# A change to a kernel

A Trainium2 kernel in raw Bass. Each change is traced through the code before it is run; then its result is given, and at the end why.

## The inputs

From the reference program:

~~~python
kernel_name = 'mk_perceiver_d1_seqx_r8_0be8db'
~~~

The reference program's inputs, by name, type and shape:

~~~text
x: float32 [1, 64, 512]
ctx_4096: float32 [1, 6272, 512]
L0_xattn_Wq: float32 [512, 4096]
L0_xattn_bq: float32 [4096]
L0_xattn_Wkv: float32 [512, 2048]
L0_xattn_bkv: float32 [2048]
L0_xattn_Wo: float32 [4096, 512]
L0_xattn_bo: float32 [512]
L0_attn_codes_attn: int32 [4, 512, 512]
L0_attn_scales_attn: float32 [4, 512, 8]
L0_attn_codes_gu: int32 [2, 1792, 512]
L0_attn_scales_gu: float32 [2, 1792, 8]
L0_attn_codes_down: int32 [512, 1792]
L0_attn_scales_down: float32 [512, 28]
L0_attn_lora_A_h: float32 [6, 16, 512]
L0_attn_lora_A_down: float32 [16, 1792]
L0_attn_lora_B_attn: float32 [4, 512, 16]
L0_attn_lora_B_gu: float32 [2, 1792, 16]
L0_attn_lora_B_down: float32 [512, 16]
L0_ffn_W_base: float32 [512, 512]
L0_ffn_b_base: float32 [512]
L0_ffn_enc0: float32 [32, 512]
L0_ffn_enc1: float32 [8, 512]
L0_ffn_coefs0: float32 [3, 512, 32]
L0_ffn_coefs1: float32 [3, 512, 8]
L0_ffn_mask0: bool [3, 512, 32]
L0_ffn_mask1: bool [3, 512, 8]
~~~

## The kernel

This version passes the check below. Parts that the changes do not touch are left out, as marked.

~~~python
from contextlib import ExitStack
import numpy as np
import concourse.bass as bass
from concourse import mybir
ALU = mybir.AluOpType
ACT = mybir.ActivationFunctionType
AX_X = mybir.AxisListType.X
F32 = mybir.dt.float32
F32R = mybir.dt.float32r
I32 = mybir.dt.int32
U16 = mybir.dt.uint16
U8 = mybir.dt.uint8
BF16 = mybir.dt.bfloat16
P = 128
HID = 512
KT = HID // P
TOK = 64
KEYS = 6272
D = 128
NKV = 8
G = 4
NH = NKV * G
ROWS = G * TOK
RT = ROWS // P
CT = 7
CHUNK = CT * P
NCH = KEYS // CHUNK
HALF = CHUNK // 2
SCALE = float(1.0 / np.sqrt(D))
FFN = 1792
FT = FFN // P
RANK = 16
R0, R1, NEXP = 32, 8, 3
RR = R0 + R1
# ... lines 35 to 39 left out
TW = 512
# ... lines 41 to 47 left out
GU_COLS = 2 * FFN // TW
GU_TILES = KT * GU_COLS
NT = ATT_TILES + GU_TILES + FT
EXTRA = NT - NCH * NKV
PIECE = CHUNK // 4
# ... lines 53 to 57 left out
    nc.tensor.matmul(out, hi, rhi, start=start, stop=False)
    nc.tensor.matmul(out, hi, rlo, start=False, stop=False)
    return nc.tensor.matmul(out, lo, rhi, start=False, stop=stop)
def wait_apart(eng, sem, value, passed):
    eng.wait_ge(sem, value)
    eng.sem_inc(passed, 1)
def perceiver_block(nc, x, ctx_t, wq, bq, wkv, bk, bv, wo, bo, codes, scales, lora_a, lora_a_down, lora_b,
                    lora_b_down, w_base, b_base, enc, coefs, mask, fourier, ident_in, out):
    with ExitStack() as top:
        def sem(name):
            return top.enter_context(nc.semaphore(name))
        where = {}
        def sb(stack, name, shape, dt):
            handle = stack.enter_context(nc.sbuf_tensor(name, shape, dt))
            where[name] = nc.sbuf_base - 4 * int(np.prod(shape[1:]))
# ... lines 73 to 75 left out
        weights = nc.dram_tensor("expanded_weights", [NT - EXTRA, P, TW], F32).ap()
        four_dram = nc.dram_tensor("folded_fourier", [RR, HID], F32).ap()
        ident = sb(top, "ident", [P, P], F32)
# ... lines 79 to 85 left out
        q_hi = sb(phase1, "q_hi", [P, NKV, ROWS], F32R)
        q_lo = sb(phase1, "q_lo", [P, NKV, ROWS], F32R)
        bk_sb = sb(phase1, "bk_sb", [P, NKV], F32)
        even_hi = sb(phase1, "ctx_even_hi", [P, KT, CHUNK], F32R)
        even_lo = sb(phase1, "ctx_even_lo", [P, KT, CHUNK], F32R)
        prologue(nc, ctx_t, x, wq, bq, wkv, bk, bv, coefs, mask, fourier, ident_in, ident, acc, denom, mins,
                 bv_sb, bk_sb, four_dram, wkv_hi, wkv_lo, q_hi, q_lo, even_hi, even_lo, sem, sb, psum)
        attention_and_tail(nc, ctx_t, codes, scales, weights, wo, bo, lora_a, lora_a_down, lora_b, lora_b_down, w_base,
                           b_base, enc, out, x, four_dram, ident, acc, denom, mins, bk_sb, bv_sb, wkv_hi, wkv_lo,
                           q_hi, q_lo, even_hi, even_lo, where, sem, sb, psum)
        phase1.close()
def prologue(nc, ctx_t, x, wq, bq, wkv, bk, bv, coefs, mask, fourier, ident_in, ident, acc, denom, mins, bv_sb,
             bk_sb, four_dram, wkv_hi, wkv_lo, q_hi, q_lo, ctx_hi, ctx_lo, sem, sb, psum):
    STAGES = 3
    WQ_SLOTS = 4
    NG = NH // 8
    CTX_LOADS = KT // 2
    with ExitStack() as st:
        x_sb = sb(st, "x_in_sb", [TOK, HID], F32)
        w_four = sb(st, "w_four_out", [RR, HID], F32)
        xhat = sb(st, "xhat0", [TOK, HID], F32)
        stats = sb(st, "stats0", [TOK, 6], F32)
        mv = sb(st, "mv0", [TOK, 4], F32)
# ... lines 109 to 130 left out
        def staged(n):
            slot = n % STAGES
# ... lines 133 to 140 left out
        def _(sp):
            sp.dma_start(x_sb[:], x).then_inc(x_in, 16)
            sp.dma_start(ident[:], ident_in).then_inc(x_in, 16)
            for g in range(NG * 2):
                if g == 2:
                    for dst, src in ((bq_sb, bq), (bk_sb, bk), (bv_sb, bv)):
                        sp.dma_start(dst[:], src).then_inc(vecs_in, 16)
                if g >= WQ_SLOTS:
                    sp.wait_ge(q_psum, g - WQ_SLOTS + 1)
                sp.dma_start(wq_sb[:, g % WQ_SLOTS], wq[:, :, g * TW:(g + 1) * TW]).then_inc(
                    wq_in[g % WQ_SLOTS], 16)
            sp.wait_ge(folded_out, 1)
            sp.dma_start(four_dram, w_four[:]).then_inc(four_stored, 16)
            sp.wait_ge(four_stored, 16)
        @block.scalar
        def _(act):
            def load(n):
                src, place, _, _ = staged(n)
                act.dma_start(place, src).then_inc(stage_in[n % STAGES], 16)
            load(0)
            act.wait_ge(var_ready, 1)
            nc.scalar.activation(mv[:, 3:4], mv[:, 2:3], ACT.Sqrt).then_inc(std_ready, 1)
# ... lines 163 to 172 left out
        def _(pool):
            pool.dma_start(co[:], coefs).then_inc(coef_in, 16)
            pool.dma_start(mk[:], mask).then_inc(coef_in, 16)
            pool.dma_start(four[:], fourier).then_inc(four_in, 16)
# ... lines 177 to 179 left out
            nc.gpsimd.tensor_tensor(cm[:], cm[:], co[:], ALU.mult).then_inc(masked, 1)
            pool.wait_ge(masked, 2)
            nc.gpsimd.tensor_tensor(ws[:], cm[:, :, 0, :], cm[:, :, 1, :], ALU.add).then_inc(masked, 1)
            pool.wait_ge(masked, 3)
            nc.gpsimd.tensor_tensor(ws[:], ws[:], cm[:, :, 2, :], ALU.add).then_inc(summed, 1)
# ... lines 185 to 188 left out
        def _(dve):
            dve.wait_ge(x_in, 32)
            nc.vector.bn_stats(stats[:], x_sb[:]).then_inc(ln_step, 1)
            dve.wait_ge(ln_step, 1)
            nc.vector.bn_aggr(mv[:, 0:2], stats[:]).then_inc(ln_step, 1)
            dve.wait_ge(ln_step, 2)
            nc.vector.tensor_scalar(mv[:, 2:3], mv[:, 1:2], EPS, None, ALU.add).then_inc(var_ready, 1)
            dve.wait_ge(std_ready, 1)
            nc.vector.reciprocal(mv[:, 2:3], mv[:, 3:4]).then_inc(ln_step, 1)
            dve.wait_ge(ln_step, 3)
            nc.vector.tensor_scalar(xhat[:], x_sb[:], mv[:, 0:1], mv[:, 2:3], ALU.subtract,
                                    ALU.mult).then_inc(xhat_ready, 1)
# ... lines 201 to 207 left out
            def finish_queries(g):
                dve.wait_ge(q_psum, 2 * g + 2)
                heads = q_f[:, g % 2].rearrange("p (h t) -> p h t", h=8)
                nc.vector.tensor_tensor(heads, p_q[:, g % 2].rearrange("p (h t) -> p h t", h=8),
                                        bq_sb[:, 8 * g:8 * g + 8].unsqueeze(2).broadcast_to([P, 8, TOK]),
                                        ALU.add).then_inc(q_biased, 1)
# ... lines 214 to 216 left out
                nc.vector.tensor_copy(q_hi[:, two], q3).then_inc(q_rounded, 1)
                dve.wait_ge(q_rounded, g + 1)
                nc.vector.tensor_tensor(q_lo[:, two], q3, q_hi[:, two].bitcast(F32), ALU.subtract)
            for n in range(LOADS):
# ... lines 221 to 223 left out
                if n == 0:
                    dve.wait_ge(folded, 1)
                    nc.vector.tensor_scalar(w_four[:], p_w[:], 0.5, None, ALU.mult).then_inc(folded_out, 1)
            finish_queries(NG - 1)
        @block.tensor
        def _(pe):
# ... lines 230 to 239 left out
            for g in range(2 * NG):
# ... lines 241 to 243 left out
                for h in range(4):
                    col = (g % 2) * 4 * TOK + h * TOK
                    for k in range(KT):
                        m = nc.tensor.matmul(p_q[:, (g // 2) % 2, col:col + TOK],
                                             wq_sb[:, g % WQ_SLOTS, k, h * D:(h + 1) * D], xt[:, k, :],
                                             start=(k == 0), stop=(k == KT - 1))
                m.then_inc(q_psum, 1)
def attention_and_tail(nc, ctx_t, codes, scales, weights, wo, bo, lora_a, lora_a_down, lora_b, lora_b_down, w_base,
                       b_base, enc, out, x, four_dram, ident, acc, denom, mins, bk_sb, bv_sb, wkv_hi, wkv_lo,
                       q_hi, q_lo, even_hi, even_lo, where, sem, sb, psum):
    with ExitStack() as st:
        ctx_st = sb(st, "ctx_st", [P, PIECE], F32)
        ctx_hi = [even_hi, sb(st, "ctx_odd_hi", [P, KT, CHUNK], F32R)]
        ctx_lo = [even_lo, sb(st, "ctx_odd_lo", [P, KT, CHUNK], F32R)]
        v_hi = sb(st, "v_hi", [P, CT, 2 * D], F32R)
        v_lo = sb(st, "v_lo", [P, CT, 2 * D], F32R)
        k_hi = sb(st, "k_hi", [P, CHUNK], F32R)
# ... lines 261 to 264 left out
        o_t = sb(st, "o_t", [P, ROWS], F32)
# ... lines 266 to 275 left out
        p_t = psum(st, "p_t", [P, 2, 512])
# ... lines 277 to 279 left out
        kv_psum, kv_rounded, kv_split = sem("kv_psum"), sem("kv_rounded"), sem("kv_split")
# ... lines 281 to 290 left out
        NB = NCH * NKV
# ... lines 292 to 295 left out
        def k_use(s, h, c):
            return 2 + KV_USES * (4 * s + h // 2) + CT + 2 * (h % 2) + c
# ... lines 298 to 301 left out
        RING_ODD = 6
        WB = RING_ODD + 4 * (NKV // 2)
        WO_SLOTS = NH // 2
        SLOTS = (NH + NT - EXTRA) // 2
        ITEMS = SLOTS + KT // 2
        GU_FIRST = ATT_TILES
        GU_PAIRS = GU_COLS // 2
        GU_STEPS = GU_PAIRS + 1
# ... lines 310 to 315 stand in the diff
            return nc.alloc_sbuf_tensor_at(name, shape, F32, offset=where[place] + skip)
        ring_odd = over("ring_odd", [P, RING_ODD, 2, TW], "ctx_odd_hi")
        extra = over("extra_tiles", [P, EXTRA, TW], "ctx_odd_hi", RING_ODD * 2 * TW * 4)
        ring_hi = over("ring_hi", [P, KT, 2 * NKV * D], "wkv_hi")
        ring_lo = over("ring_lo", [P, KT, 2 * NKV * D], "wkv_lo")
        def place_in_turn(place, tensors):
            got, skip = [], 0
            for name, shape in tensors:
                got.append(over(name, shape, place, skip))
                skip += -(-4 * int(np.prod(shape[1:])) // 32) * 32
# ... lines 326 to 347 stand in the diff
        w_in = [sem(f"w_in{i}") for i in range(WB)]
        w_used, small_in, late_in = sem("w_used"), sem("small_in"), sem("late_in")
        rows_in, gated_in = sem("rows_in"), sem("gated_in")
        denom_summed, inverted, divided = sem("denom_summed"), sem("inverted"), sem("divided")
        attn_turned, attn_t = sem("attn_turned"), sem("attn_t")
# ... lines 353 to 359 stand in the diff
        def tile_quarters(n):
            m = n % WB
            if m < RING_ODD:
                return ring_odd[:, m].rearrange("p t (b c) -> p (t b) c", b=2)
            pair, which = divmod(m - RING_ODD, 4)
            slab = ring_hi if which % 2 == 0 else ring_lo
            first = (which // 2 * NKV + 2 * pair) * D
            return slab[:, :, first:first + 2 * D]
        def tile_of(n, j):
            return tile_quarters(n)[:, 2 * j:2 * j + 2]
        def as_quarters(bank):
            return bank.rearrange("p (b c) -> p b c", b=2)
        def tile_number(n, j):
            tile = 2 * n - NH
            pair, k = divmod((tile - GU_FIRST) // 2, KT)
# ... lines 375 to 383 left out
        def step(name):
            if name not in names:
                names[name] = sem(name)
            return names[name]
        block = st.enter_context(nc.Block())
        @block.sync
        def _(sp):
            def load_ctx(s, piece, first=False):
                if not first:
                    sp.wait_ge(ctx_split, PIECES * (s - 1) + piece)
                k, q = piece // 4, piece % 4
                sp.dma_start(ctx_st[:], ctx_t[s, k, :, q * PIECE:(q + 1) * PIECE]).then_inc(ctx_in, 16)
            def codes_of(n, first=False):
                if not first:
                    sp.wait_ge(code_narrow, n)
                sp.dma_start(code[:], codes[n]).then_inc(code_in, 16)
            def scales_of(n, first=False):
                if not first:
                    sp.wait_ge(scaled, n)
                for b in range(2):
                    sp.dma_start(scale[b * QBLK:(b + 1) * QBLK, :],
                                 scales[n, b].partition_broadcast(QBLK)).then_inc(scale_in, 16)
            def load_slot(n):
                if n >= WB:
                    old = n - WB
                    if old in SUMMED:
                        sp.wait_ge(step("qkv_summed"), max(1, old - SUMMED[0] - KT + 1))
                    else:
                        sp.wait_ge(w_used, old + 1 if old < SUMMED[0] else old + 1 - len(SUMMED))
                if WO_SLOTS <= n < SLOTS:
                    sp.wait_ge(weight_out, 16 * (tile_number(n, 1) + 1))
                for j in range(2):
                    sp.dma_start(tile_of(n, j), as_quarters(tile_source(n, j))).then_inc(w_in[n % WB], 16)
# ... lines 417 to 422 stand in the diff
            def chunk(s, last):
                piece = 0
                for pair in range(NKV // 2):
                    n = NKV * s + 2 * pair
                    start = n == 0
                    def load(q):
                        if not last and q < PAIR_PIECES[pair]:
                            load_ctx(s + 1, piece + q, start and q == 0)
                    end = last and pair == NKV // 2 - 1
                    load(0)
                    codes_of(n + 2)
# ... lines 434 to 453 stand in the diff
                            sp.dma_start(dst, src).then_inc(small_in, 16)
# ... lines 455 to 475 stand in the diff
                load_slot(slot)
            sp.wait_ge(step("final"), 1)
            sp.dma_start(out, res[:]).then_inc(step("stored"), 16)
            sp.wait_ge(step("stored"), 16)
        @block.gpsimd
        def _(pool):
# ... lines 482 to 493 left out
            def line(j, slot):
                nc.gpsimd.tensor_scalar(slots[:, slot, :], code16[:], LINES[j][0], LINES[j][1], ALU.mult,
                                        ALU.add).then_inc(pool_lines, 1)
            def first_lines(n, first=False):
# ... lines 498 to 502 left out
                if not first:
                    wait_apart(pool, weight_out, 16 * min(n, NB), pool_passed)
# ... lines 505 to 508 left out
            def join(n):
# ... lines 510 to 514 left out
                nc.gpsimd.tensor_tensor(place, slots[:, 0, :], scale[:], ALU.mult).then_inc(scaled, 1)
            def add_rowsum(i, h):
                wait_apart(pool, alpha_ready, i + 1, pool_passed)
                nc.gpsimd.tensor_tensor(denom[:, h, :], denom[:, h, :], alpha[:, h % 4, :], ALU.mult).then_inc(
# ... lines 519 to 521 left out
                nc.gpsimd.tensor_tensor(denom[:, h, :], denom[:, h, :], rowsum[:, h % 4, :], ALU.add).then_inc(
# ... lines 523 to 528 left out
            def chunk(s, par, last):
                piece = 0
                for pair in range(NKV // 2):
# ... lines 532 to 535 left out
                    end = last and pair == NKV // 2 - 1
# ... lines 537 to 544 left out
                    last_line(n + 1)
                    narrow(n + 2)
                    split(3)
                    add_rowsum(n + 1, 2 * pair + 1)
# ... lines 549 to 554 stand in the diff
                    piece += PAIR_PIECES[pair]
            chunk(0, 0, False)
            for s2 in range(0, NCH // 2 - 1):
                chunk(2 * s2 + 1, 1, False)
                chunk(2 * s2 + 2, 0, False)
            chunk(NCH - 2, 1, False)
            chunk(NCH - 1, 0, True)
# ... lines 562 to 568 left out
        def _(pe):
            def project_keys(bank, half, h, c, k):
# ... lines 571 to 575 left out
                if k == KT - 1:
                    m.then_inc(kv_psum, 1)
# ... lines 578 to 586 left out
            def turn_probs(i, c, skip):
# ... lines 588 to 591 left out
                for t in range(2 * c, min(2 * c + 2, CT)):
                    for r in range(RT):
                        col = (t % 2) * ROWS + r * P
                        m = nc.tensor.transpose(p_t[:, c % 2, col:col + P], probs[:, r, t * P:(t + 1) * P], ident[:])
                m.then_inc(pt_psum, 1)
            def scores(i, h, kuse, static):
                for c in range(2):
                    pe.wait_ge(kv_split, kuse + c + 1)
                    for r in range(RT):
                        bank = p_s[:, r, 0:HALF] if c == 0 else p_kv[:, k_bank((h - 1) % NKV, r), 0:HALF]
# ... lines 602 to 607 left out
            def values(s, h, half):
                for t in range(CT):
# ... lines 610 to 618 left out
                    m.then_inc(kv_psum, 1)
            def prev_values(s, h):
                i = NKV * s + h - 1
                hp = (h - 1) % NKV
                pair = 4 * s + h // 2 - (1 if h % 2 == 0 else 0)
                pe.wait_ge(pt_split, 4 * i + 4)
                pe.wait_ge(kv_split, 2 + KV_USES * pair + CT)
                if not static_first(i):
                    pe.wait_ge(o_out, i)
                d = slice((hp % 2) * D, (hp % 2 + 1) * D)
                for t in range(CT):
                    m = split_matmuls(nc, p_o[:, 0:ROWS], v_hi[:, t, d], v_lo[:, t, d], pt_hi[:, t], pt_lo[:, t],
                                      start=(t == 0), stop=(t == CT - 1))
# ... lines 632 to 643 stand in the diff
                for k in range(KT):
                    m = nc.tensor.transpose(dst[:, k * TOK:(k + 1) * TOK], src[:, k * P:(k + 1) * P],
                                            ident[0:TOK, 0:TOK])
                m.then_inc(step(f"{name}_turned"), 1)
            def into_rank(dst, lhs, rhs, name):
                for k in range(len(lhs)):
                    m = nc.tensor.matmul(dst, lhs[k], rhs[k], start=(k == 0), stop=(k == len(lhs) - 1))
                m.then_inc(step(name), 1)
            wo_psum, qkv_psum, down_psum = pb[WO_BANK], pb[QKV_BANK], pb[DOWN_BANK]
            def turn_attention(h):
                pe.wait_ge(divided, h + 1)
                if h >= 2:
                    pe.wait_ge(attn_t, h - 1)
# ... lines 657 to 662 stand in the diff
                    stream(wo_psum, [ot[:, h, (g + j) * TOK:(g + j + 1) * TOK] for j in range(2)], h + g == 0,
                           h == NKV - 1 and g == G - 2)
            def block_work(s, h, half, first, last):
                i = NKV * s + h
                first = first and h == 0
                last = last and h == NKV - 1
                kuse = 0 if first else k_use(s, h, 0) - 2 - (CT if h % 2 == 0 else 0)
# ... lines 670 to 672 left out
                if last:
                    pe.wait_ge(scores_out, 4 * NB)
# ... lines 675 to 690 left out
                pe.wait_ge(kv_split, k_use(s, h, 0) - 1)
# ... lines 692 to 697 left out
                pe.wait_ge(kv_split, k_use(s, h, 1) - 1)
# ... lines 699 to 728 left out
            turn("z", z, pb[TURN_BANK])
            pe.wait_ge(small_in, 16 * len(smalls))
            pe.wait_ge(step("z_t"), 1)
            into_rank(pb[RANK_BANK][0:3 * RANK, 0:TOK], [la[:, k, 0:3 * RANK] for k in range(KT)],
                      [zt[:, k] for k in range(KT)], "low_qkv")
# ... lines 734 to 760 stand in the diff
                    pe.wait_ge(step("h_t"), c - 1)
                for j in range(2 if c < GU_PAIRS else 1):
                    m = nc.tensor.transpose(pb[c % 2][:, j * P:(j + 1) * P], gate[:, c % 2, 4, j * P:(j + 1) * P],
                                            ident[:])
                m.then_inc(step("h_turned"), 1)
            def gated_pair(c):
                bank = pb[GU_BANKS[c % 2]]
                if c == 0:
                    pe.wait_ge(gated_in, 16 * len(gateds))
                if c >= 2:
                    pe.wait_ge(step("h_ready"), c - 1)
                for k in range(KT):
                    stream(bank, [yts[k], yts[k]], k == 0)
                pe.wait_ge(step("e_gu"), 1)
# ... lines 775 to 782 stand in the diff
                pe.wait_ge(step("h_ready"), GU_PAIRS - 1)
                for k in range(KT):
                    if k % 2 == 0:
                        n = used[0]
                        used[0] += 1
                        pe.wait_ge(w_in[n % WB], 32 * (n // WB + 1))
                    tile = tile_of(n, k % 2)
                    for i in range(2):
                        m = nc.tensor.matmul(bank[HALVES[i], 0:2 * P].rearrange("p (j c) -> p j c", j=2), yts[k],
                                             tile[:, :, i * P:(i + 1) * P], start=(k == 0), stop=False)
                    if k % 2 == 1:
                        m.then_inc(w_used, 1)
# ... lines 795 to 802 stand in the diff
                    m = nc.tensor.matmul(pb[RANK_BANK][0:RANK, 0:TOK], lad[:, t], ht[:, t], start=(t == 0),
                                         stop=(t == FT - 1))
                return m
            for c in range(GU_PAIRS):
                gated_pair(c)
                if c >= 1:
# ... lines 809 to 815 stand in the diff
                if n == 2:
                    turn_gated(GU_PAIRS)
            low_down(0, FT - EXTRA)
            pe.wait_ge(step("h_t"), GU_STEPS)
            low_down(FT - EXTRA, FT).then_inc(step("low_d"), 1)
            pe.wait_ge(scaled, NT)
            for e in range(EXTRA):
# ... lines 823 to 830 stand in the diff
            into_rank(pb[RANK_BANK][0:RR, 0:TOK], [en[:, k] for k in range(KT)], [z2t[:, k] for k in range(KT)],
                      "low_f")
            for n in range(KT // 2):
                stream(wo_psum, [z2t[:, 2 * n + j] for j in range(2)], n == 0, upper_done=(n == KT // 2 - 1))
            pe.wait_ge(step("e_f"), 1)
            nc.tensor.matmul(wo_psum[LOWER, :], e_f[:], w_four[:], start=False, stop=True).then_inc(step("f_psum"), 1)
        @block.scalar
        def _(act):
            def round_kv(use, dst, src, bias=None):
                act.wait_ge(kv_psum, use + 1)
                nc.scalar.activation(dst, src, ACT.Identity, bias=0.0 if bias is None else bias).then_inc(kv_rounded, 1)
# ... lines 842 to 850 left out
            def output_out(i):
                act.wait_ge(o_psum, i + 1)
                nc.scalar.activation(o_t[:], p_o[:, 0:ROWS], ACT.Copy).then_inc(o_out, 1)
            def round_ctx(s, h, par, q, last):
# ... lines 855 to 859 left out
                nc.scalar.activation(ctx_hi[1 - par][:, piece // 4, keys], ctx_st[:], ACT.Copy).then_inc(ctx_rounded, 1)
# ... lines 861 to 869 left out
            def root(n):
                act.wait_ge(step(f"variance{n}"), 1)
                nc.scalar.activation(mv[:, n, 3:4], mv[:, n, 2:3], ACT.Sqrt).then_inc(step(f"deviation{n}"), 1)
            def divide(h):
                act.wait_ge(inverted, h + 1)
                act.wait_ge(ot_added, (NCH - 1) * NKV + h + 1)
# ... lines 876 to 949 left out
        def _(dve):
            def split_kv(use, dst, src, hi, bias=None):
                dve.wait_ge(kv_rounded, use + 1)
                if bias is None:
                    nc.vector.tensor_tensor(dst, src, hi.bitcast(F32), ALU.subtract).then_inc(kv_split, 1)
# ... lines 955 to 975 left out
            def score_stats(i, h, half):
                now = 0 if half else 3
                for c in range(2):
                    for r in range(RT):
                        bank = p_s[:, r, 0:HALF] if c == 0 else p_kv[:, k_bank((h - 1) % NKV, r), 0:HALF]
# ... lines 981 to 990 left out
            def larger(slot, other):
                nc.vector.tensor_tensor(slots[:, slot, :], slots[:, slot, :], slots[:, other, :], ALU.max).then_inc(merged, 1)
# ... lines 993 to 1015 left out
            def invert(h):
                dve.wait_ge(denom_summed, (NCH - 1) * NKV + h + 1)
                nc.vector.reciprocal(denom[:, h, :], denom[:, h, :]).then_inc(inverted, 1)
            def attention_t(h):
                dve.wait_ge(attn_turned, h + 1)
                nc.vector.tensor_scalar(ot[:, h, :], pb[h % 2][:, 0:ROWS], bv_sb[:, h:h + 1], None,
                                        ALU.add).then_inc(attn_t, 1)
# ... lines 1023 to 1025 left out
            def sum_q_k(n):
                q, k = WO_SLOTS + n, WO_SLOTS + pairs + n
                for p in (q, k):
                    dve.wait_ge(w_in[p % WB], 32 * (p // WB + 1))
                nc.vector.tensor_tensor(sum_quarters(n), tile_quarters(q), tile_quarters(k),
                                        ALU.add).then_inc(step("q_k_summed"), 1)
            def sum_v(n):
                p = WO_SLOTS + 2 * pairs + n
                dst = sum_quarters(n)
                dve.wait_ge(step("q_k_summed"), n + 1)
                dve.wait_ge(w_in[p % WB], 32 * (p // WB + 1))
                nc.vector.tensor_tensor(dst, dst, tile_quarters(p), ALU.add).then_inc(step("qkv_summed"), 1)
            def add_halves(dst, bank, other, name):
                nc.vector.tensor_tensor(dst[:], bank[UPPER, :], other[:], ALU.add).then_inc(step(name), 1)
                dve.wait_ge(step(name), 1)
            def norm(n, rows, dst, meanwhile=None):
                dve.wait_ge(step(f"rows{n}"), 1)
                nc.vector.bn_stats(stats[:, n], rows).then_inc(step(f"moments{n}"), 1)
                dve.wait_ge(step(f"moments{n}"), 1)
                nc.vector.bn_aggr(mv[:, n, 0:2], stats[:, n]).then_inc(step(f"mean{n}"), 1)
                dve.wait_ge(step(f"mean{n}"), 1)
                nc.vector.tensor_scalar(mv[:, n, 2:3], mv[:, n, 1:2], EPS, None, ALU.add).then_inc(step(f"variance{n}"), 1)
# ... lines 1048 to 1050 left out
                nc.vector.reciprocal(mv[:, n, 2:3], mv[:, n, 3:4]).then_inc(step(f"inverse{n}"), 1)
                dve.wait_ge(step(f"inverse{n}"), 1)
                nc.vector.tensor_scalar(dst, rows, mv[:, n, 0:1], mv[:, n, 2:3], ALU.subtract,
                                        ALU.mult).then_inc(step(f"normed{n}"), 1)
            def turned(name, dst, bank):
                dve.wait_ge(step(f"{name}_turned"), 1)
                nc.vector.tensor_copy(dst[:], bank[:, 0:KT * TOK].rearrange("p (k t) -> p k t", k=KT)).then_inc(
# ... lines 1058 to 1124 left out
            dve.wait_ge(step("x_bo"), 1)
            dve.wait_ge(w_used, WO_SLOTS)
            add_halves(xa, pb[WO_BANK], x_bo, "wo_upper_added")
            nc.vector.tensor_tensor(xa[:], pb[WO_BANK][LOWER, :], xa[:], ALU.add).then_inc(step("rows0"), 1)
            norm(0, xa[:], z[:])
            turned("z", zt, pb[TURN_BANK])
            merge(NB, 0)
            dve.wait_ge(step("low_qkv"), 1)
# ... lines 1133 to 1157 stand in the diff
                dve.wait_ge(step("h_turned"), c + 1)
                bank = pb[c % 2]
                if c < GU_PAIRS:
                    for j in range(2):
                        m = nc.vector.tensor_copy(
                            ht[:, 4 * c:4 * c + 4, :].rearrange("p (i j) t -> p j i t", j=2)[:, j],
                            bank[:, j * P:(j + 1) * P].rearrange("p (i t) -> p i t", i=2))
# ... lines 1165 to 1168 left out
            for c in range(GU_STEPS):
                bank = pb[GU_BANKS[c % 2]]
                w = 2 * P if c < GU_PAIRS else P
                dve.wait_ge(step("exp_gate"), c + 1)
                nc.vector.tensor_scalar(gate[:, c % 2, 1, 0:w], gate[:, c % 2, 0, 0:w], 1.0, None, ALU.add).then_inc(
# ... lines 1174 to 1177 left out
                nc.vector.tensor_tensor(gate[:, c % 2, 3, 0:w], gate[:, c % 2, 2, 0:w], bank[:, 0:w],
                                        ALU.mult).then_inc(step("silu"), 1)
# ... lines 1180 to 1182 left out
                nc.vector.tensor_tensor(gate[:, c % 2, 4, 0:w], gate[:, c % 2, 3, 0:w], bank[:, w:2 * w],
                                        ALU.mult).then_inc(step("h_ready"), 1)
                if c == 0:
                    merge(NB + 1, 4)
                    merge(NB + 1, 5)
                else:
# ... lines 1189 to 1195 stand in the diff
            dve.wait_ge(step("d_psum"), 1)
            nc.vector.tensor_tensor(xb[:], pb[DOWN_BANK][LOWER, :], xb[:], ALU.add).then_inc(step("rows1"), 1)
            norm(1, xb[:], z2[:])
            dve.wait_ge(late_in, 16 * len(late))
            nc.vector.tensor_tensor(sums[:], xb[:], bb_sb[:], ALU.add).then_inc(step("with_bb"), 1)
            turned("z2", z2t, pb[TURN_BANK])
            dve.wait_ge(step("low_f"), 1)
            nc.vector.tensor_copy(e_f[:], pb[RANK_BANK][0:RR, 0:TOK]).then_inc(step("e_f"), 1)
            dve.wait_ge(step("with_bb"), 1)
            dve.wait_ge(w_used, ITEMS - len(SUMMED))
            add_halves(res, pb[WO_BANK], sums, "res_upper")
            dve.wait_ge(step("f_psum"), 1)
            nc.vector.tensor_tensor(res[:], pb[WO_BANK][LOWER, :], res[:], ALU.add).then_inc(step("final"), 1)
# ... lines 1209 to 1217 left out
def kernel(**inputs):
# ... lines 1219 to 1223 left out
    def k_tiles(m):
        return m.reshape(-1, P, m.shape[1]).transpose(1, 0, 2)
    def weight_tiles(m):
        o, i = m.shape
        return m.T.reshape(i // P, P, o // TW, TW).transpose(0, 2, 1, 3).reshape(-1, P, TW)
    def scale_tiles(m):
        o, b = m.shape
        return m.T.reshape(b // 2, 2, o // TW, TW).transpose(0, 2, 1, 3).reshape(-1, 2, TW)
    def all_tiles(f, att, gate_up, down):
# ... lines 1233 to 1243 stand in the diff
        "x": a["x"].reshape(TOK, HID),
        "ctx_t": a["ctx_4096"].reshape(NCH, CHUNK, KT, P).transpose(0, 2, 3, 1),
        "wq": k_tiles(a["L0_xattn_Wq"]),
        "bq": a["L0_xattn_bq"].reshape(NH, D).T,
        "wkv": k_tiles(a["L0_xattn_Wkv"]),
        "bk": a["L0_xattn_bkv"][:NKV * D].reshape(NKV, D).T,
        "bv": a["L0_xattn_bkv"][NKV * D:].reshape(NKV, D).T,
        "wo": a["L0_xattn_Wo"].reshape(NH, D, HID),
# ... lines 1252 to 1258 stand in the diff
        "w_base": k_tiles(a["L0_ffn_W_base"].T),
        "b_base": a["L0_ffn_b_base"],
        "enc": k_tiles(_np.concatenate([a["L0_ffn_enc0"], a["L0_ffn_enc1"]], 0).T),
        "coefs": coefs.transpose(1, 0, 2).reshape(KT, P, NEXP, RR).transpose(1, 0, 2, 3),
        "mask": mask.transpose(1, 0, 2).reshape(KT, P, NEXP, RR).transpose(1, 0, 2, 3),
        "fourier": k_tiles(fourier_matrix(HID)),
        "ident": _np.eye(P, dtype=_np.float32),
# ... lines 1266 to 1276 left out
~~~

## The check

Each version is built for the chip and then run in the instruction-level simulator with its race detector on. The run must end, and the outputs must be finite and agree with the reference within bounds. A version can fail by a data race, a semaphore race, a deadlock, NaN or inf, wrong values, a read of memory that it has not written, or a refusal by the build. The simulator fills memory that was never written with NaN and refuses most reads of bytes that still belong to an earlier tile.

## Change 1, to the kernel above

~~~diff
--- before.py
+++ after.py
@@ -310,6 +310,7 @@
         LAST = GU_COLS - 1
         UPPER = slice(TOK, 2 * TOK)
         LOWER = slice(0, TOK)
+        AHEAD = ((0, 3), (3, 6), (6, 9), (9, 12), (12, 14), (14, 16), (16, 18), (18, 22))
         SUMMED = range(WO_SLOTS, WO_SLOTS + 3 * KT // 2)
         LAST_I = NB - 1
         def over(name, shape, place, skip=0):
@@ -326,22 +327,22 @@
             return got
         row = [TOK, HID]
         turned_rows = [P, KT, TOK]
-        ot, qkv_sum, x_sb, bo_sb, x_bo, la, lb_qkv, lb_o, e_qkv = place_in_turn("ctx_even_hi", (
+        ot, qkv_sum, x_sb, bo_sb, x_bo, la, lb_qkv, lb_o = place_in_turn("ctx_even_hi", (
             ("ot", [P, NKV, ROWS]), ("qkv_sum", [P, KT, TW]), ("x_sb", row), ("bo_sb", row), ("x_bo", row),
-            ("la", [P, KT, 6 * RANK]), ("lb_qkv", [3 * RANK, HID]), ("lb_o", [RANK, HID]),
-            ("e_qkv", [3 * RANK, TOK])))
-        lb_gu, lad, en, e_f = place_in_turn("q_hi", (
-            ("lb_gu", [RANK, 2, FFN]), ("lad", [P, FT, RANK]), ("en", [P, KT, RR]), ("e_f", [RR, TOK])))
-        xa, z, av, zt = place_in_turn("k_hi", (("xa", row), ("z", row), ("av", row), ("zt", turned_rows)))
+            ("la", [P, KT, 7 * RANK]), ("lb_qkv", [3 * RANK, HID]), ("lb_o", [RANK, HID])))
+        lb_gu, lad, en, e_f, e_qkv, e_gu = place_in_turn("q_hi", (
+            ("lb_gu", [3 * RANK, FFN]), ("lad", [P, FT, RANK]), ("en", [P, KT, RR]), ("e_f", [RR, TOK]),
+            ("e_qkv", [3 * RANK, TOK]), ("e_gu", [3 * RANK, TOK])))
+        xa, z, halves, zt = place_in_turn("k_hi", (("xa", row), ("z", row), ("halves", [P, HID]), ("zt", turned_rows)))
         y, y_xa, xb, z2, sums, res, at, yt = place_in_turn("v_hi", (
             ("y", row), ("y_xa", row), ("xb", row), ("z2", row), ("sums", row), ("res", row),
             ("at", turned_rows), ("yt", turned_rows)))
         gate, ht = place_in_turn("pt_hi", (("gate", [P, 2, 5, 2 * P]), ("ht", [P, FT, TOK])))
         bb_sb, lb_d, w_four, z2t = place_in_turn("probs", (
             ("bb_sb", row), ("lb_d", [RANK, HID]), ("w_four", [RR, HID]), ("z2t", turned_rows)))
-        e_small, = place_in_turn("o_t", (("e_small", [RANK, 4, TOK]),))
-        stats, mv, spare = place_in_turn("ctx_st", (
-            ("stats", [TOK, 2, 6]), ("mv", [TOK, 2, 4]), ("spare", [P, 8])))
+        e_small, = place_in_turn("o_t", (("e_small", [RANK, 2, TOK]),))
+        stats, mv, spare, two_idents = place_in_turn("ctx_st", (
+            ("stats", [TOK, 2, 6]), ("mv", [TOK, 2, 4]), ("spare", [P, 8]), ("two_idents", [P, TOK])))
         pb = [p_kv[:, 0], p_kv[:, 1], p_s[:, 0], p_s[:, 1], p_t[:, 0], p_t[:, 1], p_o[:], p_ot[:]]
         WO_BANK, TURN_BANK, RANK_BANK, QKV_BANK, DOWN_BANK = 2, 3, 4, 5, 7
         GU_BANKS = (5, 6)
@@ -353,7 +354,7 @@
         rows = [(bo_sb[:], bo.partition_broadcast(TOK)), (x_sb[:], x)]
         smalls = [(la[:], lora_a), (lb_qkv[:], lora_b[0:3 * RANK, 0:HID]),
                   (lb_o[:], lora_b[3 * RANK:4 * RANK, 0:HID])]
-        gateds = [(lb_gu[:, 0, :], lora_b[4 * RANK:5 * RANK, :]), (lb_gu[:, 1, :], lora_b[5 * RANK:6 * RANK, :]),
+        gateds = [(lb_gu[:], lora_b[4 * RANK:7 * RANK, :]),
                   (lad[:], lora_a_down), (en[:], enc)]
         late = [(lb_d[:], lora_b_down), (bb_sb[:], b_base.partition_broadcast(TOK)), (w_four[:], four_dram)]
         names = {}
@@ -417,6 +418,15 @@
             def tile_out(n):
                 sp.wait_ge(scaled, n + 1)
                 sp.dma_start(weights[n], slots[:, 3, :]).then_inc(weight_out, 16)
+            def ring_slots(h):
+                first, end = AHEAD[h]
+                freed = (end - 1 - RING_ODD) // 4
+                if freed < 0:
+                    sp.wait_ge(kv_psum, k_use(NCH - 2, NKV - 2, 1) + 1)
+                else:
+                    sp.wait_ge(kv_psum, k_use(NCH - 1, 2 * freed, 1) + 1)
+                for n in range(first, end):
+                    load_slot(n)
             codes_of(0, True)
             scales_of(0, True)
             codes_of(1)
@@ -434,20 +444,15 @@
                     load(1)
                     tile_out(n)
                     scales_of(n + 1)
+                    if last:
+                        ring_slots(2 * pair)
                     load(2)
                     load(3)
                     if not end:
                         codes_of(n + 3)
                     load(4)
-                    if last and pair == 0:
-                        sp.wait_ge(kv_psum, k_use(s - 1, NKV - 2, 1) + 1)
-                        for slot in range(RING_ODD):
-                            load_slot(slot)
-                    if last:
-                        sp.wait_ge(kv_psum, k_use(s, 2 * pair, 1) + 1)
-                        for slot in range(RING_ODD + 4 * pair, RING_ODD + 4 * pair + 4):
-                            load_slot(slot)
                     if end:
+                        ring_slots(2 * pair + 1)
                         for dst, src in rows:
                             sp.dma_start(dst, src).then_inc(rows_in, 16)
                         for dst, src in smalls:
@@ -455,21 +460,23 @@
                         sp.wait_ge(scores_psum, 4 * NB)
                         for dst, src in gateds:
                             sp.dma_start(dst, src).then_inc(gated_in, 16)
-                        for slot in range(WB, WB + 4):
+                        for slot in range(WB, WB + 6):
                             load_slot(slot)
+                        codes_of(n + 3)
                     tile_out(n + 1)
                     scales_of(n + 2)
+                    if last and not end:
+                        ring_slots(2 * pair + 1)
                     piece += PAIR_PIECES[pair]
             chunk(0, False)
             for s in range(1, NCH - 1):
                 chunk(s, False)
             chunk(NCH - 1, True)
             sp.wait_ge(pt_psum, 4 * NB)
-            for slot in range(WB + 4, SLOTS):
-                if slot == WB + 6:
-                    codes_of(NB + 1)
+            for slot in range(WB + 6, SLOTS):
+                load_slot(slot)
+                if slot == WB + 12:
                     scales_of(NB + 1)
-                load_slot(slot)
             for dst, src in late:
                 sp.dma_start(dst, src).then_inc(late_in, 16)
             for slot in range(SLOTS, ITEMS):
@@ -549,6 +556,8 @@
                     if end:
                         wait_apart(pool, rows_in, 16 * len(rows), pool_passed)
                         nc.gpsimd.tensor_tensor(x_bo[:], x_sb[:], bo_sb[:], ALU.add).then_inc(step("x_bo"), 1)
+                        nc.gpsimd.tensor_tensor(two_idents[:], ident[:, 0:TOK], ident[:, TOK:P], ALU.add).then_inc(
+                            step("two_idents"), 1)
                     join(n + 1)
                     first_lines(n + 2)
                     split(4)
@@ -632,12 +641,12 @@
                 m.then_inc(o_psum, 1)
             used = [0]
             HALVES = (LOWER, UPPER)
-            def stream(bank, lhs, first, last=False, upper_done=False):
+            def stream(bank, lhs, first, last=False, upper_done=False, upper_first=False):
                 n = used[0]
                 used[0] += 1
                 pe.wait_ge(w_in[n % WB], 32 * (n // WB + 1))
                 for j in range(2):
-                    m = nc.tensor.matmul(as_quarters(bank[HALVES[j], :]), lhs[j], tile_of(n, j), start=first,
+                    m = nc.tensor.matmul(as_quarters(bank[HALVES[j], :]), lhs[j], tile_of(n, j), start=(first or (upper_first and j == 1)),
                                          stop=(last or (upper_done and j == 1)))
                 m.then_inc(w_used, 1)
             def turn(name, src, dst):
@@ -657,6 +666,14 @@
                 for r in range(RT):
                     m = nc.tensor.transpose(pb[h % 2][:, r * P:(r + 1) * P], acc[:, h, r, :], ident[:])
                 m.then_inc(attn_turned, 1)
+            def add_low_rank(bank, lhs, rhs):
+                nc.tensor.matmul(bank[LOWER, 0:TW // 2], lhs, rhs[:, 0:TW // 2], start=False, stop=True)
+                return nc.tensor.matmul(bank[UPPER, TW // 2:TW], lhs, rhs[:, TW // 2:TW], start=False, stop=True)
+            def turn_and_add(name, src, dst):
+                for k in range(KT):
+                    m = nc.tensor.matmul(dst[:, k * TOK:(k + 1) * TOK], src[:, k * P:(k + 1) * P], two_idents[:],
+                                         start=True, stop=True)
+                m.then_inc(step(f"{name}_turned"), 1)
             def project_out(h):
                 pe.wait_ge(attn_t, h + 1)
                 for g in range(0, G, 2):
@@ -734,27 +751,25 @@
             for k in range(KT):
                 pe.wait_ge(step("qkv_summed"), k // 2 + 1)
                 m = nc.tensor.matmul(qkv_psum[HALVES[k % 2], :], zt[:, k], qkv_sum[:, k], start=(k < 2),
-                                     stop=(k == KT - 1))
-            m.then_inc(step("qkv_upper"), 1)
+                                     stop=False)
             pe.wait_ge(step("e_qkv"), 1)
-            nc.tensor.matmul(qkv_psum[LOWER, :], e_qkv[:], lb_qkv[:], start=False, stop=True).then_inc(
-                step("qkv_psum"), 1)
+            add_low_rank(qkv_psum, e_qkv[:], lb_qkv[:]).then_inc(step("qkv_psum"), 1)
             pe.wait_ge(step("av"), 1)
-            turn("a", av, pb[TURN_BANK])
+            pe.wait_ge(step("two_idents"), 1)
+            turn_and_add("a", halves, pb[TURN_BANK])
+            nc.tensor.matmul(wo_psum[LOWER, :], ident[0:TOK, 0:TOK], z[:], start=True, stop=False)
             pe.wait_ge(step("a_t"), 1)
             into_rank(pb[RANK_BANK][0:RANK, 0:TOK], [la[:, k, 3 * RANK:4 * RANK] for k in range(KT)],
                       [at[:, k] for k in range(KT)], "low_o")
             for n in range(KT // 2):
-                stream(wo_psum, [at[:, 2 * n + j] for j in range(2)], n == 0, upper_done=(n == KT // 2 - 1))
+                stream(wo_psum, [at[:, 2 * n + j] for j in range(2)], False, upper_first=(n == 0))
             pe.wait_ge(step("e_o"), 1)
-            nc.tensor.matmul(wo_psum[LOWER, :], e_small[:, 0], lb_o[:], start=False, stop=True).then_inc(step("o_psum_t"), 1)
+            add_low_rank(wo_psum, e_small[:, 0], lb_o[:]).then_inc(step("o_psum_t"), 1)
             pe.wait_ge(step("y"), 1)
-            turn("y", y, pb[TURN_BANK])
+            turn_and_add("y", halves, pb[TURN_BANK])
             pe.wait_ge(step("y_t"), 1)
             yts = [yt[:, k] for k in range(KT)]
-            for j in range(2):
-                into_rank(pb[RANK_BANK][0:RANK, j * TOK:(j + 1) * TOK],
-                          [la[:, k, (4 + j) * RANK:(5 + j) * RANK] for k in range(KT)], yts, "low_gu")
+            into_rank(pb[RANK_BANK][0:3 * RANK, 0:TOK], [la[:, k, 4 * RANK:7 * RANK] for k in range(KT)], yts, "low_gu")
             def turn_gated(c):
                 pe.wait_ge(step("h_ready"), c + 1)
                 if c >= 2:
@@ -775,8 +790,8 @@
                 for j in range(2):
                     for i in range(2):
                         col = (2 * c + i) * 2 * P
-                        m = nc.tensor.matmul(bank[HALVES[i], j * 2 * P:(j + 1) * 2 * P], e_small[:, 1 + j],
-                                             lb_gu[:, j, col:col + 2 * P], start=False, stop=(j == 1))
+                        m = nc.tensor.matmul(bank[HALVES[i], j * 2 * P:(j + 1) * 2 * P], e_gu[2 * j * RANK:(2 * j + 1) * RANK, :],
+                                             lb_gu[2 * j * RANK:(2 * j + 1) * RANK, col:col + 2 * P], start=False, stop=(j == 1))
                 m.then_inc(step("gu_psum"), 1)
             def gated_last():
                 bank = pb[GU_BANKS[GU_PAIRS % 2]]
@@ -795,8 +810,8 @@
                 for j in range(2):
                     for i in range(2):
                         col = LAST * 2 * P + i * P
-                        m = nc.tensor.matmul(bank[HALVES[i], j * P:(j + 1) * P], e_small[:, 1 + j],
-                                             lb_gu[:, j, col:col + P], start=False, stop=(j == 1))
+                        m = nc.tensor.matmul(bank[HALVES[i], j * P:(j + 1) * P], e_gu[2 * j * RANK:(2 * j + 1) * RANK, :],
+                                             lb_gu[2 * j * RANK:(2 * j + 1) * RANK, col:col + P], start=False, stop=(j == 1))
                 m.then_inc(step("gu_psum"), 1)
             def low_down(first, last):
                 for t in range(first, last):
@@ -809,7 +824,6 @@
                     turn_gated(c - 1)
             gated_last()
             turn_gated(GU_PAIRS - 1)
-            pe.wait_ge(late_in, 16 * len(late))
             for n in range((FT - EXTRA) // 2):
                 pe.wait_ge(step("h_t"), n // 2 + 1)
                 stream(down_psum, [ht[:, 2 * n + j] for j in range(2)], n == 0)
@@ -823,8 +837,9 @@
                 m = nc.tensor.matmul(down_psum[HALVES[e], :], ht[:, FT - EXTRA + e],
                                      extra[:, e, :], start=False, stop=(e == 1))
             m.then_inc(step("d_upper"), 1)
+            pe.wait_ge(late_in, 16 * len(late))
             pe.wait_ge(step("e_d"), 1)
-            nc.tensor.matmul(down_psum[LOWER, :], e_small[:, 3], lb_d[:], start=False, stop=True).then_inc(step("d_psum"), 1)
+            nc.tensor.matmul(down_psum[LOWER, :], e_small[:, 1], lb_d[:], start=False, stop=True).then_inc(step("d_psum"), 1)
             pe.wait_ge(step("normed1"), 1)
             turn("z2", z2, pb[TURN_BANK])
             pe.wait_ge(step("z2_t"), 1)
@@ -1133,25 +1148,20 @@
             nc.vector.tensor_copy(e_qkv[:], pb[RANK_BANK][0:3 * RANK, 0:TOK]).then_inc(step("e_qkv"), 1)
             for k in range(1, 5):
                 merge(NB, k)
-            dve.wait_ge(step("qkv_upper"), 1)
-            nc.vector.tensor_scalar(av[:], pb[QKV_BANK][UPPER, :], 1.0 / 3.0, None, ALU.mult).then_inc(step("av_upper"), 1)
-            dve.wait_ge(step("av_upper"), 1)
             dve.wait_ge(step("qkv_psum"), 1)
-            nc.vector.scalar_tensor_tensor(av[:], pb[QKV_BANK][LOWER, :], 1.0 / 3.0, av[:], ALU.mult,
-                                           ALU.add).then_inc(step("av"), 1)
+            nc.vector.tensor_scalar(halves[:], pb[QKV_BANK], 1.0 / 3.0, None, ALU.mult).then_inc(step("av"), 1)
             turned("a", at, pb[TURN_BANK])
             merge(NB, 5)
             dve.wait_ge(step("low_o"), 1)
             nc.vector.tensor_copy(e_small[:, 0], pb[RANK_BANK][0:RANK, 0:TOK]).then_inc(step("e_o"), 1)
-            dve.wait_ge(w_used, WO_SLOTS + KT // 2)
-            add_halves(y, pb[WO_BANK], z, "y_upper")
             dve.wait_ge(step("o_psum_t"), 1)
-            nc.vector.tensor_tensor(y[:], pb[WO_BANK][LOWER, :], y[:], ALU.add).then_inc(step("y"), 1)
+            nc.vector.tensor_copy(halves[:], pb[WO_BANK]).then_inc(step("y"), 1)
             turned("y", yt, pb[TURN_BANK])
-            dve.wait_ge(step("low_gu"), 2)
-            nc.vector.tensor_copy(e_small[:, 1:3], pb[RANK_BANK][0:RANK, 0:2 * TOK].rearrange(
-                "p (j t) -> p j t", j=2)).then_inc(step("e_gu"), 1)
-            nc.vector.tensor_tensor(y_xa[:], y[:], xa[:], ALU.add).then_inc(step("y_plus_xa"), 1)
+            dve.wait_ge(step("low_gu"), 1)
+            nc.vector.tensor_copy(e_gu[:], pb[RANK_BANK][0:3 * RANK, 0:TOK]).then_inc(step("e_gu"), 1)
+            nc.vector.tensor_tensor(y_xa[:], pb[WO_BANK][UPPER, :], xa[:], ALU.add).then_inc(step("upper_plus_xa"), 1)
+            dve.wait_ge(step("upper_plus_xa"), 1)
+            nc.vector.tensor_tensor(y_xa[:], pb[WO_BANK][LOWER, :], y_xa[:], ALU.add).then_inc(step("y_plus_xa"), 1)
             for k in range(4):
                 merge(NB + 1, k)
             def gated_t(c):
@@ -1189,7 +1199,7 @@
                     gated_t(c - 1)
             gated_t(GU_STEPS - 1)
             dve.wait_ge(step("low_d"), 1)
-            nc.vector.tensor_copy(e_small[:, 3], pb[RANK_BANK][0:RANK, 0:TOK]).then_inc(step("e_d"), 1)
+            nc.vector.tensor_copy(e_small[:, 1], pb[RANK_BANK][0:RANK, 0:TOK]).then_inc(step("e_d"), 1)
             dve.wait_ge(step("y_plus_xa"), 1)
             dve.wait_ge(step("d_upper"), 1)
             add_halves(xb, pb[DOWN_BANK], y_xa, "xb_upper")
@@ -1233,11 +1243,13 @@
         both = gate_up.reshape(2, GU_COLS, TW // 2, -1).transpose(1, 0, 2, 3).reshape(GU_COLS, TW, -1)
         return _np.concatenate([f(m) for m in att] + [f(m) for m in both] + [f(down)])
     lb_gu = a["L0_attn_lora_B_gu"]
-    lb = _np.zeros((6 * RANK, FFN), _np.float32)
+    lb = _np.zeros((7 * RANK, FFN), _np.float32)
     for m in range(4):
         lb[m * RANK:(m + 1) * RANK, 0:HID] = a["L0_attn_lora_B_attn"][m].T
     for m in range(2):
-        lb[(4 + m) * RANK:(5 + m) * RANK] = lb_gu[m].T
+        lb[(4 + 2 * m) * RANK:(5 + 2 * m) * RANK] = lb_gu[m].T
+    la = a["L0_attn_lora_A_h"].reshape(6 * RANK, HID)
+    la = _np.concatenate([la[:5 * RANK], _np.zeros((RANK, HID), _np.float32), la[5 * RANK:]])
     coefs = _np.concatenate([a["L0_ffn_coefs0"], a["L0_ffn_coefs1"]], 2)
     mask = _np.concatenate([a["L0_ffn_mask0"], a["L0_ffn_mask1"]], 2)
     laid = {
@@ -1252,7 +1264,7 @@
         "bo": a["L0_xattn_bo"],
         "codes": all_tiles(weight_tiles, a["L0_attn_codes_attn"], a["L0_attn_codes_gu"], a["L0_attn_codes_down"]),
         "scales": all_tiles(scale_tiles, a["L0_attn_scales_attn"], a["L0_attn_scales_gu"], a["L0_attn_scales_down"]),
-        "lora_a": k_tiles(a["L0_attn_lora_A_h"].reshape(6 * RANK, HID).T),
+        "lora_a": k_tiles(la.T),
         "lora_a_down": k_tiles(a["L0_attn_lora_A_down"].T),
         "lora_b": lb,
         "lora_b_down": a["L0_attn_lora_B_down"].T,
~~~

### Trace

1. The hunks in order.
- `AHEAD` splits slots 0..21 over eight heads.
- Placement: `e_qkv` moves to the q_hi area with new `e_gu`; `lb_gu` becomes [48, FFN]; `la` widens to 7*RANK; `av` becomes `halves` [P, HID]; `e_small` shrinks to 2; `two_idents` is placed on ctx_st.
- `gateds` loads `lb_gu` in one DMA.
- SP gains `ring_slots`; slots 26 and 27 load earlier; `codes_of(57)` and `scales_of(57)` move.
- Pool writes `two_idents`.
- PE: `upper_first`, `add_low_rank`, `turn_and_add`, z through the identity into WO bank 2, one `low_gu`, row offset 32 for the up half, and a later `late_in` wait.
- DVE: one scaled copy of bank 5, one copy of bank 2, and y_xa from PSUM.
- Host: `lb` and `la` are padded.

2. Constants. NCH = 7, NB = 56, GU_TILES = 28, FT = 14. `EXTRA = NT - 56` with ATT_TILES = 16 gives NT = 58 and EXTRA = 2. WB = 22, WO_SLOTS = 16, SLOTS = 44, ITEMS = 46, SUMMED = 16..21. The line of ATT_TILES is left out; 16 fits four 512x512 matrices.

3. Does `ring_slots` overwrite live weights? `freed = (end - 1 - 6)//4` for ends 3, 6, 9, 12, 14, 16, 18, 22 gives -1, -1, 0, 1, 1, 2, 2, 3. Slots 6..9 lie in pair 0's columns, 10..13 in pair 1's, 14..17 in pair 2's, 18..21 in pair 3's. Thus h = 2 (6..8) needs pair 0; h = 3 (9..11) needs pair 1; h = 5 (14, 15) and h = 6 (16, 17) need pair 2; h = 7 needs pair 3. Each wait is the removed code's `k_use(s, 2 * pair, 1) + 1` for the highest pair touched. Ring_odd waits on chunk 5 as before. Every slot 0..21 is loaded once.

4. Can these waits stop SP? `ring_slots(3)` sits in pair 1 and waits for head 3's keys. By then `scales_of(n + 2)` and `codes_of(n + 3)` are issued, so Pool has what it needs to go on with row sums. `ring_slots(7)` stands where the old pair 3 wait stood, before rows. Pool does `add_rowsum(n + 1, ...)` before waiting on rows_in, so no loop forms. Slots 16..21 also wait on weight_out for early tiles, long stored.

5. Slots 26 and 27: `old` = 4 and 5, so w_used must reach 6, which is `project_out(2)`. SP holds `tile_out(55)` behind this. Does PE need tile 55 for head 2? It needs attn_t, divided, inverted and denom_summed; Pool's add_rowsum(55) comes before join(55), so no later SP step feeds them in the printed lines. Pool's `first_lines(56)` waits for weight_out 56*16, but the DVE's `merge(NB, 0)` stands after the whole WO stage. Lines 699 to 728 and 1058 to 1124 are left out, so the exact interleaving of head 2 is unseen.

6. `codes_of(57)` waits for code_narrow 57. Pool calls `narrow(n + 2)` = narrow(56), the 57th, ahead of join(55), and its codes were issued at `codes_of(n + 2)`. It passes. `scales_of(57)` after slot 34 waits for scaled 57, meaning join(56), meaning merge(NB, 5). That merge follows `turned("a", ...)`, which needs only slots up to 21, all loaded. Slot 34 itself needs w_used 13, inside WO. No cycle. Slots 38..43 come afterward and need qkv_summed, at most 2.

7. Bytes. ctx_even_hi area: 8192 + 8192 + 3*2048 + 1792 + 2048 + 2048 = 28416, the former total, because la grew 256 and e_qkv of 256 left. q_hi area: 7168 + 896 + 640 + 3*256 = 9472, less than before. k_hi area keeps its offsets, 7168. ctx_st has 896: 64 + 32 + 32 + 256 = 384. All fit.

8. `two_idents` overwrites ctx_st at the end of chunk 6. The last context pieces were loaded in chunk 5 (`if not last`), and Pool's own splits consumed them after the rounding. The sum of both ident halves puts 1 at p = c and p = c + 64. PE waits for `step("two_idents")`. The matmul of lhsT halves[:, 128 columns] with two_idents [128, 64] gives out[m, c] = halves[c, m] + halves[c + 64, m], the turned sum. Each k has its own columns and is a single start matmul, so clearing the bank's bits loses nothing.

9. QKV: k = 0 starts LOWER and k = 1 starts UPPER; both later accumulate. The low-rank product goes to columns 0:256 of LOWER and 256:512 of UPPER, so the two halves sum to all of it exactly once. Columns never given stop=True are then read. The Trainium skill (PSUM) says last_mm has no observable effect on hardware. The DVE waits qkv_psum on the final matmul; matmuls complete in order.

10. Output projection: `wo_psum[LOWER, :]` starts with identity times z, that is z. The old contents were read for rows0, which precedes z on the DVE. The stream has LOWER start=False and UPPER start only at n = 0, j = 1, in different quadrants, so z survives. This replaces the removed addition of z. The lost w_used wait is covered by o_psum_t on a later PE instruction.

11. Reuse of `halves`: the y copy comes after `turned("a", ...)`, so PE's reads are complete. `y_xa` takes UPPER + xa, waits upper_plus_xa, then adds LOWER: the same y + xa. Each instruction has one PSUM tensor. PE writes bank 2 again only after normed1, later in the DVE stream. `y`, `av_upper` and `qkv_upper` have no printed reader left.

12. Gate/up: host la columns are 64:80 gate, 80:96 zeros, 96:112 up; lb rows are 64:80 and 96:112. `lb_gu` loads rows 64:112, so j = 1 is at partitions 32:48 in both operands, a legal start at 32. All 48 rows of e_gu are written. low_gu is incremented once and waited at 1.

13. Are j = 0 and j = 1 different row tiles writing one bank? Yes: K = 16 at rows 0 and 32, both into bank 5 or 6, with LOWER and UPPER each hit by both. The Trainium skill (PSUM) warns that different row tiles into one bank and quadrant can collide on silicon. Nothing separates them except PE program order. Whether the simulator counts two instructions of one in-order queue as a conflict is not stated; its detector concerns accesses nothing orders, and these are issued and completed in order.

14. Remaining: `e_small[:, 1]` is written at e_d and read after it. `late_in` is waited before lb_d and well before w_four. Moving it exposes no read, since streams and low_down use ht, lad and ring tiles.

15. Weighing: values, spaces and waits agree. The riskiest new access is the row offset 32 matmul pair of step 13, followed by the unseen order behind slot 27. PE order and `step("e_gu")` close the first for the simulator as far as can be shown, so a pass is forecast with some reserve.

Verdict before the run: it passes the check (chance of passing: 75 in 100).

### Result

The version failed with a data race.

~~~text
PsumBankConflict: PSUM bank conflict (core 0): PE WRITE(p_t) and the earlier PE WRITE(p_t) both use PSUM bank 5, partitions 0-31, and nothing orders them: the earlier instruction is PE instruction #6670 and engine PE is only synchronized with PE instructions through #6661. PSUM collision: two Tensor Engine matmuls from different row tiles (stationary operands at SBUF partitions 0 and 32, tiling mode 32x64) write the same PSUM bank quadrant (partitions 0-63 and 0-63) without ordering. The PE array runs different row tiles of one tiling mode concurrently; on trn2 this is NRT error 1004 (PSUM_COLLISION) at 4 or more fp32 columns per matmul and silently wrong sums at 1-2 columns.
Prior Instruction I-11238 :  PE Matmult wait:S[e_gu]>=1 out=[dt.float32@p_t_set+512:[[1024, 64], [1, 256]]] in=[dt.float32@lb_gu_346_set:[[1792, 16], [1, 256]], dt.float32@e_gu_351_set:[[64, 16], [1, 64]]] start_tensor_calc=False stop_tensor_calc=False tile_size=(32, 64) tile_position=(0, 0) 
Current Instruction I-11240 :  PE Matmult out=[dt.float32@p_t_set+768:[[1024, 64], [1, 256]]] in=[dt.float32@lb_gu_346_set+57344:[[1792, 16], [1, 256]], dt.float32@e_gu_351_set+2048:[[64, 16], [1, 64]]] start_tensor_calc=False stop_tensor_calc=True tile_size=(32, 64) tile_position=(32, 0) 
~~~

## Trying a fix

Step 13 found the pair. Queue order does not separate row tiles: bank 5's gate matmul at `tile_position` (32j, 0), j = 0, must complete before j = 1 writes. A PE wait supplies that and keeps the shared `lb_gu` layout; `gated_last` repeats the slip.

~~~diff
--- before.py
+++ after.py
@@ -793,4 +793,7 @@
                         m = nc.tensor.matmul(bank[HALVES[i], j * 2 * P:(j + 1) * 2 * P], e_gu[2 * j * RANK:(2 * j + 1) * RANK, :],
                                              lb_gu[2 * j * RANK:(2 * j + 1) * RANK, col:col + 2 * P], start=False, stop=(j == 1))
+                    if j == 0:
+                        m.then_inc(step("gate_rank"), 1)
+                        pe.wait_ge(step("gate_rank"), c + 1)
                 m.then_inc(step("gu_psum"), 1)
             def gated_last():
@@ -813,4 +816,7 @@
                         m = nc.tensor.matmul(bank[HALVES[i], j * P:(j + 1) * P], e_gu[2 * j * RANK:(2 * j + 1) * RANK, :],
                                              lb_gu[2 * j * RANK:(2 * j + 1) * RANK, col:col + P], start=False, stop=(j == 1))
+                    if j == 0:
+                        m.then_inc(step("gate_rank"), 1)
+                        pe.wait_ge(step("gate_rank"), GU_PAIRS + 1)
                 m.then_inc(step("gu_psum"), 1)
             def low_down(first, last):
~~~

The increment sits on the second gate matmul, which completes after the first, so both precede the up product. Counts run 1, 2, 3 in `gated_pair` and 4 in `gated_last`; each increment precedes its own wait, so PE cannot block there. The next use of either bank waits on `h_ready`. One semaphore is added. The unrun tail after the first gate pair could still hide a fault, but its printed waits agree, so a pass is likely. Chance of passing: 86 in 100.

The patched version passed the check.

The pass confirms that a PE wait between the gate and the up products removes the reported conflict; the patched version was not run on a chip. The patch cures the fault: the earlier row tile completes before the other writes, in `gated_pair` and in `gated_last`. The shared layout and the zero rows stay. The two edits were not tested apart.

## Why change 1 failed

The deciding rule is in the message: different row tiles of one tiling mode may not write one bank and quadrant unordered, and disjoint columns do not help. In the passing kernel `e_small[:, 1 + j]` and `lb_gu[:, j, ...]` both lay on partitions 0 to 15, one row tile. The fault is one of the chip too: the message gives error 1004 on trn2 at 4 or more fp32 columns, and these products have 256 columns in `gated_pair` and 128 in `gated_last`.

The trace in hindsight. Step 13 found the pair and closed it wrongly: "these are issued and completed in order". The Trainium skill (TensorE) says that matmuls of different row tiles run concurrently, about 4 ns apart in start; completing in order does not keep their PSUM writes apart. The same step stated that "Nothing separates them except PE program order", which was already the fault, and set the warning aside as a matter of silicon.

The slices, K = 16, and `HALVES[i]` shared by both j values were all printed. Step 15's claim that PE order and `step("e_gu")` close the risk falls too: that wait precedes all four matmuls. The patched version puts its wait between the second and the third.

To carry over. When a change moves a small-K stationary operand to another 32-partition start, list the matmuls around it that write the same PSUM bank and quadrant: different row tiles of one tiling mode can collide there, even in disjoint columns and in program order, unless a wait on the earlier one's completion stands between them.
